# A change to a kernel

A Trainium2 kernel in raw Bass. Each change is traced through the code before it is run; then its result is given, and at the end why.

## The inputs

The reference program's inputs, by name, type and shape:

~~~text
x: float32 [16, 64, 256]
ctx_512: float32 [16, 64, 64]
L0_xattn_Wq: float32 [2048, 256]
L0_xattn_w_kc_q: float32 [16, 128, 192]
L0_xattn_w_kc_kv: float32 [16, 128, 64]
L0_xattn_W_qr: float32 [16, 192, 64]
L0_xattn_W_kr: float32 [16, 64, 64]
L0_xattn_Wo: float32 [256, 2048]
L0_ffn_router_w: float32 [16, 256]
L0_ffn_expert_bias: float32 [16]
L0_ffn_gate_proj: float32 [16, 256, 224]
L0_ffn_up_proj: float32 [16, 256, 224]
L0_ffn_down_proj: float32 [16, 224, 256]
~~~

## The kernel

This version passes the check below. Parts that the changes do not touch are left out, as marked.

~~~python
from contextlib import ExitStack
import numpy as np
import concourse.bass as bass
from concourse import mybir
F32 = mybir.dt.float32
F16 = mybir.dt.float16
I32 = mybir.dt.int32
U32 = mybir.dt.uint32
ALU = mybir.AluOpType
ACT = mybir.ActivationFunctionType
AX = mybir.AxisListType
P = 128
B, S, D = 16, 64, 256
L, DC = 64, 64
H, K, CQ, R = 16, 128, 192, 64
E, F, TOPK = 16, 224, 4
T = B * S // P
IC = D // P
FH = F // 2
NP = H // 2
EPS = 1e-5
XR = D + E
NT = (B * S * TOPK - E) // P + E
UN = 4
AHEAD = 3
BEHIND = 2
NG = -(-(NT + 1) // UN)
NOWHERE = 8192
C_IDN, C_ROPE_C, C_ROPE_S, C_HALF, C_IOTA, C_STEP, C_UPTO, C_G, C_TRI, C_END = (
    int(v) for v in np.cumsum([0, P, DC, DC, 2, P, T, E * E, 1, P]))
def build(nc, x, ctxd, const, wqrT, wkrT, kcqT_a, kcqT_b, wq, kckv, woT, rwT, bias, wgu, wd, out):
    with ExitStack() as es:
        def sb(name, shape, dt=F32):
            return es.enter_context(nc.sbuf_tensor(name, shape, dt))
        def sem(name):
            return es.enter_context(nc.semaphore(name))
        X = sb("X", [P, T, D])
        XN = sb("XN", [P, T, D])
        XNT = sb("XNT", [P, IC, T * P])
        KVD = sb("KVD", [P, B, DC])
        CN = sb("CN", [P, C_END])
        IDN = CN[:, C_IDN:C_IDN + P]
        RC = CN[:, C_ROPE_C:C_ROPE_C + DC]
        RS = CN[:, C_ROPE_S:C_ROPE_S + DC]
        HALF = CN[:, C_HALF:C_HALF + 2]
        IOTA = CN[:, C_IOTA:C_IOTA + E]
        IOTAP = CN[:, C_IOTA:C_IOTA + P]
        STEP = CN[:, C_STEP:C_STEP + T]
        UPTO = CN[:, C_UPTO:C_UPTO + E * E].rearrange("p (e f) -> p e f", e=E)
        GCOL = CN[:, C_G:C_G + 1]
        KR = sb("KR", [P, B, DC])
        KVT = sb("KVT", [P, B, L])
        BD = sb("BD", [P, 2, P])
        QREG = sb("QREG", [P, H * CQ])
        WQR = QREG[0:R, :].rearrange("p (h q) -> p h q", h=H)
        WKR = sb("WKR", [R, H, DC])
        WORK = sb("WORK", [P, 2 * H * K])
        KCA = WORK[:, 0:H * K].rearrange("p (h k) -> p h k", h=H)
        KCB = WORK[0:CQ - P, H * K:].rearrange("p (h k) -> p h k", h=H)
        STAGE = sb("STAGE", [P, 2 * H * D])
        WQ = STAGE[:, 0:H * D].rearrange("p (h i) -> p h i", h=H)
        WO = STAGE[:, H * D:].rearrange("p (h i) -> p h i", h=H)
        WD = STAGE[0:FH, :].rearrange("p (e c i) -> p e c i", e=E, c=2)
        KCKV = sb("KCKV", [P, H, DC])
        CA = sb("CA", [P, H, DC])
        CB = sb("CB", [CQ - P, H, DC])
        EK = sb("EK", [P, H, DC])
        M = sb("M", [P, IC, H, DC])
        N = sb("N", [P, NP, D])
        EKT = XNT[:, 1, 0:4 * P].rearrange("p (u q k) -> p u q k", u=2, q=2)
        KT1 = XNT[:, 0, :].rearrange("p (b d) -> p b d", d=DC)
        MT2 = N[:, 4:8, :].rearrange("p (u q) i -> p u q i", u=2)
        GQ = QREG[:, 0:NP * P].rearrange("p (q n) -> p q n", q=NP)
        KVS = QREG[:, NP * P:NP * P + 2 * L].rearrange("p (b l) -> p b l", b=2)
        PR = WORK[:, 0:1024].rearrange("p (b q l) -> p b q l", b=2, q=NP)
        PT = WORK[:, 1024:2048].rearrange("p (b n) -> p b n", b=2)
        CT = WORK[:, 2048:3072].rearrange("p (q n) -> p q n", q=NP)
        NM = sb("NM", [P, 2, NP])
        SM = sb("SM", [P, 2, NP])
        RI = sb("RI", [P, 2, NP])
        ST6 = sb("ST6", [P, T, 6])
        MV = sb("MV", [P, T, 2])
        VE = sb("VE", [P, T])
        RSTD = sb("RSTD", [P, T])
# ... lines 85 to 88 left out
        MH = sb("MH", [P, 1])
        XE = sb("XE", [P, XR])
        XN2 = XE[:, 0:D]
        XN2C = sb("XN2C", [P, IC, P])
        RW = sb("RW", [P, IC, E])
        BI = sb("BI", [P, E])
        LG = sb("LG", [P, E])
# ... lines 96 to 102 left out
        OH = sb("OH", [P, TOPK, E])
        OW = sb("OW", [P, TOPK, E])
        OR = sb("OR", [P, TOPK, E])
        MT = sb("MT", [P, E], F16)
        IOTAH = sb("IOTAH", [P, P], F16)
        TRI = sb("TRI", [P, P], F16)
        ONES = sb("ONES", [P, P], F16)
        RUN = sb("RUN", [P, E])
        RK = sb("RK", [P, E])
# ... lines 112 to 117 left out
        TOK = sb("TOK", [P, 1])
        OHS = sb("OHS", [P, TOPK, P], F16)
        VEJ = sb("VEJ", [P, TOPK, P], F16)
        CMP = sb("CMP", [P, E, T])
        TE = sb("TE", [P, E])
        TR = sb("TR", [P, E])
        CUM = sb("CUM", [P, E, E])
        CI = sb("CI", [P, E])
        FL = sb("FL", [P, 2, E])
        EG = sb("EG", [P, 4])
        TAB = sb("TAB", [1, P], I32)
        INVT = WORK[:, 0:P]
        OHC = WORK[:, P:2 * P]
        OHCT = WORK[:, 2 * P:3 * P]
        INVZ = sb("INVZ", [P, NT])
        SLOT = sb("SLOT", [P, NG * UN + AHEAD + BEHIND, 2], U32)
        IDX = sb("IDX", [P, UN, 2], U32)
        XG = XN[:, 0:5, :].rearrange("p t i -> p (t i)")[:, 0:UN * XR].rearrange("p (u i) -> p u i", u=UN)
        XGT = XN[:, 5:7, :].rearrange("p t (c n) -> p t c n", c=IC)
        YW = WORK[:, 0:UN * D].rearrange("p (u i) -> p u i", u=UN)
        WC = sb("WC", [P, UN])
        ZERO = sb("ZERO", [P, D])
        WGU = sb("WGU", [P, E, IC, 2 * F])
        SG = WORK[:, 3072:3072 + 2 * F].rearrange("p (b f) -> p b f", b=2)
        AC = WORK[:, 3584:3584 + 2 * F].rearrange("p (b f) -> p b f", b=2)
        ACT_T = CA[0:FH, :, :].rearrange("p h d -> p (h d)")[:, 0:4 * P].rearrange("p (b c n) -> p b c n", b=2, c=2)
        bank = [es.enter_context(nc.psum_tensor(f"bank{i}", [P, 512], F32)) for i in range(8)]
        ld = {n: sem(f"ld_{n}") for n in ("x", "kv", "const", "qr", "kc0", "kc1", "wq0", "wq1", "kckv", "wo0", "wo1",
                                          "router", "wgu", "wd")}
        setup = sem("setup")
        ln_stats, ln_aggr, ln_eps, ln_rstd, ln_done = (sem(n) for n in ("ln_stats", "ln_aggr", "ln_eps", "ln_rstd", "ln_done"))
        ropa, ropc = sem("rope_products"), sem("rope_done")
        xt_done, xt_evac = sem("xt_done"), sem("xt_evac")
        kvt_done, kvt_evac = sem("kvt_done"), sem("kvt_evac")
        mt2_done, mt2_evac = sem("mt2_done"), sem("mt2_evac")
        c_done, c_evac = sem("c_done"), sem("c_evac")
        kt_done, kt_evac = sem("kt_done"), sem("kt_evac")
        ek_done, ek_evac = sem("ek_done"), sem("ek_evac")
        m_done, m_evac = sem("m_done"), sem("m_evac")
        n_done, n_evac = sem("n_done"), sem("n_evac")
# ... lines 158 to 179 left out
        rows = nc.dram_tensor("rows", (B * S, XR), F32, kind="Internal").ap()
        odd = nc.dram_tensor("odd", (B * S, D), F32, kind="Internal").ap()
# ... lines 182 to 185 left out
        def no_tile(t):
            return isinstance(t, int) and not 0 <= t < T
# ... lines 188 to 200 left out
        def _(sp):
            def heads(name, g, *transfers):
                h = slice(8 * g, 8 * g + 8)
                for dst, src in transfers:
                    sp.dma_start(dst[:, h, :], src[:, h, :]).then_inc(ld[f"{name}{g}"], 16)
            sp.dma_start(KCKV[:, :, :], kckv).then_inc(ld["kckv"], 16)
            heads("wo", 0, (WO, woT))
            sp.dma_start(WQR[:, :, :], wqrT).then_inc(ld["qr"], 16)
            sp.dma_start(WKR[:, :, :], wkrT).then_inc(ld["qr"], 16)
            heads("kc", 0, (KCA, kcqT_a), (KCB, kcqT_b))
            heads("wq", 0, (WQ, wq))
            sp.dma_start(CN[:, :], const).then_inc(ld["const"], 16)
            sp.dma_start(X[:, :, :], x).then_inc(ld["x"], 16)
            heads("kc", 1, (KCA, kcqT_a), (KCB, kcqT_b))
            sp.dma_start(KVD[:, :, :], ctxd).then_inc(ld["kv"], 16)
            heads("wq", 1, (WQ, wq))
            heads("wo", 1, (WO, woT))
            sp.dma_start(RW[:, :, :], rwT).then_inc(ld["router"], 16)
            sp.dma_start(BI[:, :], bias).then_inc(ld["router"], 16)
            sp.dma_start(WGU[:, :, :, :], wgu).then_inc(ld["wgu"], 16)
            sp.wait_ge(m_done, 4)
            sp.wait_ge(n_done, 4)
            sp.dma_start(WD, wd).then_inc(ld["wd"], 16)
            sp.wait_ge(setup, 2)
            sp.dma_start(odd.rearrange("(t p) i -> p t i", p=P), ZERO[:, :].unsqueeze(1).to_broadcast([P, T, D])).then_inc(zeroed, 16)
            def store(t):
                if not no_tile(t):
                    sp.wait_ge(x1_done, t + 1)
                    sp.dma_start(out[bass.ts(t, P), :], X[:, bass.ds(t, 1), :].rearrange("p a i -> p (a i)")).then_inc(x1_stored, 16)
                    sp.wait_ge(l2_done, t + 1)
                    sp.dma_start(rows[bass.ts(t, P), 0:D], XE[:, 0:D]).then_inc(row_stored, 16)
                if not no_tile(t - 1):
                    sp.wait_ge(wt_done, t)
                    sp.dma_start(rows[bass.ts(t - 1, P), D:XR], XE[:, D:XR]).then_inc(weight_stored, 16)
            store(0)
            with sp.Fori(1, T) as t:
                store(t)
            store(T)
        @block.gpsimd
        def _(gp):
            gp.memset(MH[:, :], -0.5).then_inc(setup, 1)
            gp.memset(ZERO[:, :], 0.0).then_inc(setup, 1)
            gp.wait_ge(setup, 2)
            gp.wait_ge(ln_eps, 1)
            gp.tensor_tensor(RSTD[:, :], VE[:, :], MH[:, :].to_broadcast([P, T]), ALU.pow).then_inc(ln_rstd, 1)
            gp.wait_ge(ropc, 1)
            def rows_twice(t):
                if no_tile(t):
                    return
                if positive(t):
                    gp.wait_ge(ctx_done, 2 * t)
                gp.tensor_tensor(BD[:, :, :].rearrange("p b (c d) -> p b c d", c=2),
                                 KR[:, bass.ds(2 * t, 2), :].unsqueeze(2).to_broadcast([P, 2, 2, DC]),
                                 HALF[:, :].unsqueeze(1).unsqueeze(3).to_broadcast([P, 2, 2, DC]),
                                 ALU.mult).then_inc(bd_ready, 1)
            def keys(t):
                if no_tile(t):
                    return
                if positive(t):
                    gp.wait_ge(s_done, 2 * t)
                gp.tensor_copy(KVS[:, :, :], KVT[:, bass.ds(2 * t, 2), :]).then_inc(keys_ready, 1)
            def rstd2(t):
                if no_tile(t):
                    return
                gp.wait_ge(l2_eps, t + 1)
                gp.tensor_tensor(RSTD2[:, :], VE2[:, :], MH[:, :], ALU.pow).then_inc(l2_rstd, 1)
            def step(i):
                rows_twice(i)
                rstd2(i - 1)
                keys(i + 1)
            gp.wait_ge(c_done, 4)
            gp.wait_ge(kvt_evac, 5)
# ... lines 273 to 329 left out
        def _(act):
            def evac(dst, src):
                return act.activation(dst, src, ACT.Copy)
            def rotated(g):
                h = slice(4 * g, 4 * g + 4)
                act.wait_ge(c_done, g + 1)
                evac(CA[:, h, :], bank[g % 2][:, 0:256].rearrange("p (h d) -> p h d", h=4)).then_inc(c_evac, 1)
                evac(CB[:, h, :], bank[g % 2][0:CQ - P, 256:512].rearrange("p (h d) -> p h d", h=4)).then_inc(c_evac, 1)
            def compressed(g):
                act.wait_ge(kt_done, g + 1)
                if g >= 2:
                    act.wait_ge(ek_done, g - 1)
                evac(EKT[:, g % 2, :, :], bank[2 + g % 2][:, 0:256].rearrange("p (q k) -> p q k", q=2)).then_inc(kt_evac, 1)
            def compressed_turned(g):
                act.wait_ge(ek_done, g + 1)
                evac(EK[:, 4 * g:4 * g + 4, :],
                     bank[2 + g % 2][:, 256:512].rearrange("p (h d) -> p h d", h=4)).then_inc(ek_evac, 1)
            def absorbed(g):
                act.wait_ge(mt2_done, g + 1)
                if g >= 2:
                    act.wait_ge(m_done, g - 1)
                evac(MT2[:, g % 2, :, :], bank[4 + g % 2][:, :].rearrange("p (q i) -> p q i", q=2)).then_inc(mt2_evac, 1)
            def turned(g):
                act.wait_ge(m_done, g + 1)
                evac(M[:, :, 4 * g:4 * g + 4, :],
                     bank[6 + g % 2][:, :].rearrange("p (c h d) -> p c h d", c=IC, h=4)).then_inc(m_evac, 1)
            for g in range(6):
                if g < 4:
                    rotated(g)
                if 2 <= g < 6:
                    compressed_turned(g - 2)
                if 1 <= g < 5:
                    compressed(g - 1)
                if 2 <= g < 6:
                    absorbed(g - 2)
                if 3 <= g < 6:
                    turned(g - 3)
            for lo, q, b, n in ((0, 0, 0, 8), (64, 0, 1, 8), (0, 1, 8, 8), (64, 1, 9, 7), (64, 1, 0, 1)):
                o = 0 if n > 1 else 7
                act.wait_ge(kvt_done, q + 1)
                evac(KVT[lo:lo + 64, b:b + n, :],
                     bank[q][lo:lo + 64, o * L:(o + n) * L].rearrange("p (b l) -> p b l", b=n)).then_inc(kvt_evac, 1)
            for q in range(4):
                act.wait_ge(xt_done, q + 1)
                evac(XNT[:, :, 2 * q * P:(2 * q + 2) * P],
                     bank[2 + q][:, :].rearrange("p (c n) -> p c n", c=IC)).then_inc(xt_evac, 1)
                if q == 0:
                    turned(3)
            act.wait_ge(setup, 2)
            def queries(t, g):
                if no_tile(t):
                    return
                act.wait_ge(g_done, 2 * t + g + 1)
                if positive(t):
                    act.wait_ge(s_done, 2 * t)
                evac(GQ[:, 4 * g:4 * g + 4, :], bank[g][:, :].rearrange("p (q n) -> p q n", q=4)).then_inc(g_evac, 1)
            def exp(t, b):
                if no_tile(t):
# ... lines 388 to 423 left out
            def step(i):
                xt2(i - 2)
                exp(i, 0)
                top(i - 2)
                exp(i, 1)
                pt(i, 0)
                queries(i + 1, 0)
                latent(i, 0)
                pt(i, 1)
                queries(i + 1, 1)
                latent(i, 1)
# ... lines 435 to 495 left out
        def _(dve):
            def output_weights(j):
                dve.wait_ge(n_done, j + 1)
                dve.tensor_copy(N[:, 2 * j:2 * j + 2, :],
                                bank[(6, 7, 4, 5)[j]][:, :].rearrange("p (h o) -> p h o", h=2)).then_inc(n_evac, 1)
            output_weights(0)
            output_weights(1)
            dve.wait_ge(ld["x"], 16)
            for t in range(T):
                dve.bn_stats(ST6[:, t, :], X[:, t, :]).then_inc(ln_stats, 1)
            for t in range(T):
                dve.wait_ge(ln_stats, t + 1)
                dve.bn_aggr(MV[:, t, :], ST6[:, t, :]).then_inc(ln_aggr, 1)
            dve.wait_ge(ln_aggr, T)
            dve.tensor_scalar(VE[:, :], MV[:, :, 1], EPS, None, ALU.add).then_inc(ln_eps, 1)
            dve.wait_ge(ld["kv"], 16)
            dve.wait_ge(ld["const"], 16)
            hd = DC // 2
            for lo in (0, hd):
                src = hd - lo
                dve.tensor_tensor(KT1[:, :, lo:lo + hd], KVD[:, :, src:src + hd],
                                  RS[:, lo:lo + hd].unsqueeze(1).to_broadcast([P, B, hd]), ALU.mult).then_inc(ropa, 1)
            dve.tensor_tensor(KR[:, :, :], KVD[:, :, :], RC[:, :].unsqueeze(1).to_broadcast([P, B, DC]),
                              ALU.mult).then_inc(ropa, 1)
            dve.wait_ge(ropa, 3)
            dve.tensor_tensor(KR[:, :, :], KR[:, :, :], KT1[:, :, :], ALU.add).then_inc(ropc, 1)
            dve.wait_ge(ln_rstd, 1)
            for t in range(T):
                dve.tensor_scalar(XN[:, t, :], X[:, t, :], MV[:, t, 0:1], RSTD[:, t:t + 1],
                                  ALU.subtract, ALU.mult).then_inc(ln_done, 1)
            dve.wait_ge(setup, 2)
            def maximum(t, b):
                if no_tile(t):
                    return
                dve.wait_ge(s_done, 2 * t + b + 1)
                dve.tensor_reduce(NM[:, b, :], bank[2 + b][:, :].rearrange("p (q l) -> p q l", q=NP), AX.X, ALU.max,
                                  negate=True).then_inc(max_done, 1)
            def norm(t, b):
                if no_tile(t):
                    return
                u = 2 * t + b
                dve.wait_ge(exp_done, NP * (u + 1))
                dve.reciprocal(RI[:, b, :], SM[:, b, :]).then_inc(rcp_done, 1)
                dve.wait_ge(rcp_done, u + 1)
                dve.tensor_tensor(PR[:, b, :, :], PR[:, b, :, :], RI[:, b, :].unsqueeze(2).to_broadcast([P, NP, L]),
                                  ALU.mult).then_inc(norm_done, 1)
# ... lines 542 to 544 left out
            def residual(t):
                if no_tile(t):
                    return
                dve.wait_ge(out_done, t + 1)
                xt = X[:, bass.ds(t, 1), :].rearrange("p a i -> p (a i)")
                dve.tensor_tensor(xt, bank[6][:, 0:D], xt, ALU.add).then_inc(x1_done, 1)
                wait_alone(x1_done, t + 1)
                dve.bn_stats(ST62[:, :], xt).then_inc(l2_stats, 1)
                wait_alone(l2_stats, t + 1)
                dve.bn_aggr(MV2[:, :], ST62[:, :]).then_inc(l2_aggr, 1)
                dve.wait_ge(l2_aggr, t + 1)
                dve.tensor_scalar(VE2[:, :], MV2[:, 1:2], EPS, None, ALU.add).then_inc(l2_eps, 1)
# ... lines 557 to 639 left out
            def rank(t):
# ... lines 641 to 645 left out
                dve.wait_ge(ohs_done, 8 * t + 8)
                dve.tensor_scalar(TOK[:, :], TOK[:, :], float(P), None, ALU.add).then_inc(tok_done, 1)
            def step(i, first=False):
                rank(i - 3)
                maximum(i, 0)
                maximum(i, 1)
                if first:
                    output_weights(2)
                    output_weights(3)
                router(i - 2)
                norm(i, 0)
                residual(i - 1)
                norm(i, 1)
                norm2(i - 1)
                weights(i - 2)
                tally(i - 2)
            dve.tensor_copy(IOTAH[:, :], CN[:, C_IOTA:C_IOTA + P]).then_inc(casts, 1)
            dve.tensor_copy(TRI[:, :], CN[:, C_TRI:C_TRI + P]).then_inc(casts, 1)
            dve.memset(ONES[:, :], 1.0).then_inc(casts, 1)
# ... lines 665 to 770 left out
        def _(pe):
            def rotated(g):
                pe.wait_ge(ld["qr"], 32)
                if g >= 2:
                    pe.wait_ge(c_evac, 2 * g - 2)
                for h in range(4 * g, 4 * g + 4):
                    o = (h % 4) * DC
                    pe.matmul(bank[g % 2][:, o:o + DC], WQR[:, h, 0:P], WKR[:, h, :], start=True, stop=True)
                    last = pe.matmul(bank[g % 2][0:CQ - P, 256 + o:256 + o + DC], WQR[:, h, P:CQ], WKR[:, h, :],
                                     start=True, stop=True)
                last.then_inc(c_done, 1)
            def compressed(g):
                pe.wait_ge(ld[f"kc{g // 2}"], 32)
                pe.wait_ge(c_evac, 2 * g + 2)
                if g >= 2:
                    pe.wait_ge(ek_evac, g - 1)
                for q in range(2):
                    for stat, mov in ((CA, KCA), (CB, KCB)):
                        for h2 in range(2):
                            h = 4 * g + 2 * q + h2
                            last = pe.matmul(bank[2 + g % 2][64 * h2:64 * h2 + 64, q * P:(q + 1) * P], stat[:, h, :],
                                             mov[:, h, :], start=(stat is CA), stop=(stat is CB))
                last.then_inc(kt_done, 1)
            def compressed_turned(g):
                pe.wait_ge(ld["const"], 16)
                pe.wait_ge(kt_evac, g + 1)
                for q in range(2):
                    last = pe.transpose(bank[2 + g % 2][:, 256 + q * P:256 + (q + 1) * P], EKT[:, g % 2, q, :], IDN)
                last.then_inc(ek_done, 1)
            def absorbed(g):
                pe.wait_ge(ld[f"wq{g // 2}"], 16)
                pe.wait_ge(ek_evac, g + 1)
                if g >= 2:
                    pe.wait_ge(mt2_evac, g - 1)
                for h in range(4 * g, 4 * g + 4):
                    q, h2 = h % 4 // 2, h % 2
                    last = pe.matmul(bank[4 + g % 2][64 * h2:64 * h2 + 64, q * D:(q + 1) * D], EK[:, h, :], WQ[:, h, :],
                                     start=True, stop=True)
                last.then_inc(mt2_done, 1)
            def turned(g):
                pe.wait_ge(ld["const"], 16)
                pe.wait_ge(mt2_evac, g + 1)
                if g >= 2:
                    pe.wait_ge(m_evac, g - 1)
                else:
                    pe.wait_ge(n_evac, g + 1)
                for c in range(IC):
                    for q in range(2):
                        o = (2 * c + q) * P
                        last = pe.transpose(bank[6 + g % 2][:, o:o + P], MT2[:, g % 2, q, c * P:(c + 1) * P], IDN)
                last.then_inc(m_done, 1)
            def output_weights(j):
                pe.wait_ge(ld["kckv"], 16)
                pe.wait_ge(ld[f"wo{j // 2}"], 16)
                if j >= 2:
                    pe.wait_ge(xt_evac, 4)
                for p2 in range(2):
                    for h2 in range(2):
                        h = 4 * j + 2 * p2 + h2
                        last = pe.matmul(bank[(6, 7, 4, 5)[j]][64 * p2:64 * p2 + 64, h2 * D:(h2 + 1) * D], KCKV[:, h, :],
                                         WO[:, h, :], start=True, stop=True)
                last.then_inc(n_done, 1)
            output_weights(0)
            output_weights(1)
            for g in range(6):
                if g < 4:
                    rotated(g)
                if 2 <= g < 6:
                    compressed_turned(g - 2)
                if 1 <= g < 5:
                    compressed(g - 1)
                if 2 <= g < 6:
                    absorbed(g - 2)
                if 3 <= g < 6:
                    turned(g - 3)
            pe.wait_ge(ropc, 1)
            pe.wait_ge(c_evac, 8)
            for b in range(B):
                o = slice((b % 8) * L, (b % 8 + 1) * L)
                if b < B - 1:
                    last = pe.matmul(bank[b // 8][:, o], KR[0:64, b:b + 2, :].rearrange("p b d -> p (b d)"),
                                     IDN[0:64, 0:64], start=True, stop=True)
                else:
                    pe.matmul(bank[1][0:64, o], KR[0:64, b, :], IDN[0:64, 0:64], start=True, stop=True)
                    last = pe.matmul(bank[1][64:128, o], KR[64:128, 0, :], IDN[64:128, 64:128], start=True, stop=True)
                if b % 8 == 7:
                    last.then_inc(kvt_done, 1)
            pe.wait_ge(ek_evac, 4)
            pe.wait_ge(mt2_evac, 4)
            for t in range(T):
                pe.wait_ge(ln_done, t + 1)
                for c in range(IC):
                    last = pe.transpose(bank[2 + t // 2][:, c * 2 * P + (t % 2) * P:c * 2 * P + (t % 2 + 1) * P],
                                        XN[:, t, c * P:(c + 1) * P], IDN)
                if t % 2:
                    last.then_inc(xt_done, 1)
                if t == 1:
                    turned(3)
            def query(t, g, q):
                if no_tile(t):
                    return
                if q == 0 and positive(t):
                    pe.wait_ge(g_evac, 2 * t + g - 1)
                h = 8 * g + 2 * q
                for c in range(IC):
                    last = pe.matmul(bank[g][:, q * P:(q + 1) * P], M[:, c, h:h + 2, :].rearrange("p h d -> p (h d)"),
                                     XNT[:, c, bass.ts(t, P)], start=(c == 0), stop=(c == IC - 1))
                if q == 3:
                    last.then_inc(g_done, 1)
            def score(t, q):
# ... lines 881 to 889 left out
                if waits:
                    waits = [(s, n if isinstance(n, int) else pe.to_reg(n)) for s, n in waits]
                    pe.wait_ge(ld["qr"], 32)
                    for s, n in waits:
# ... lines 894 to 919 left out
            def project(t, q):
                if no_tile(t):
                    return
                if q == 0:
                    pe.wait_ge(ctx_evac, 2 * t + 2)
                    if positive(t):
                        pe.wait_ge(x1_done, t)
                m = pe.matmul(bank[6][:, 0:D], CT[:, q, :], N[:, q, :], start=(q == 0), stop=(q == NP - 1))
                if q == NP - 1:
                    m.then_inc(out_done, 1)
# ... lines 930 to 941 left out
            def logits(t):
                if no_tile(t):
                    return
                pe.wait_ge(xt2_evac, t + 1)
                for c in range(IC):
                    last = pe.matmul(bank[4][:, D:D + E], XN2C[:, c, :], RW[:, c, :], start=(c == 0), stop=(c == IC - 1))
                last.then_inc(lg_done, 1)
            def ranks(t):
                if no_tile(t):
                    return
                pe.wait_ge(mt_done, t + 1)
                pe.wait_ge(ctx_evac, latents(t + 1, 1))
                if positive(t):
                    pe.wait_ge(rk_read, t)
                pe.matmul(bank[5][:, 0:E], TRI[:, :], MT[:, :], start=True, stop=True)
                pe.matmul(bank[5][:, E:2 * E], ONES[:, :], MT[:, :], start=True, stop=True).then_inc(rk_done, 1)
# ... lines 958 to 966 left out
            def step(i, first=False):
# ... lines 968 to 971 left out
                if first:
                    output_weights(2)
                    output_weights(3)
# ... lines 975 to 987 left out
                attend(i, 1)
            pe.wait_ge(setup, 2)
            pe.wait_ge(ld["router"], 32)
            for g in range(2):
                pe.wait_ge(m_evac, 2 * g + 2)
                pe.wait_ge(xt_evac, 1)
                pe.wait_ge(kvt_evac, 5)
                for q in range(4):
# ... lines 996 to 1078 left out
_OUT = ((B, S, D), "float32")
def kernel(**inputs):
# ... lines 1081 to 1083 left out
    def w(name):
        return a["L0_xattn_" + name]
# ... lines 1086 to 1094 left out
    const = np.concatenate([np.eye(P, dtype=np.float32), np.concatenate([cos, cos]), np.concatenate([sin, sin]),
                            np.repeat(np.eye(2, dtype=np.float32), P // 2, axis=0),
                            np.tile(np.arange(P, dtype=np.float32), (P, 1)),
                            np.tile(np.arange(T, dtype=np.float32) * P, (P, 1)),
                            np.tile(upto.reshape(1, E * E), (P, 1)),
                            np.arange(P, dtype=np.float32).reshape(P, 1), ahead], axis=1)
    kvd = a["ctx_512"].transpose(1, 0, 2)
    arrays = {
# ... lines 1103 to 1105 left out
        "wqrT": w("W_qr").transpose(2, 0, 1),
        "wkrT": w("W_kr").transpose(2, 0, 1),
        "kcqT_a": w("w_kc_q").transpose(2, 0, 1)[:P],
        "kcqT_b": w("w_kc_q").transpose(2, 0, 1)[P:],
# ... lines 1110 to 1119 left out
    args = [nc.dram_tensor(k, v.shape, mybir.dt.from_np(v.dtype), kind="ExternalInput").ap() for k, v in arrays.items()]
    res = nc.dram_tensor("out", (B * S, D), F32, kind="ExternalOutput").ap()
# ... lines 1122 to 1125 left out
~~~

## The check

Each version is built for the chip and then run in the instruction-level simulator with its race detector on. The run must end, and the outputs must be finite and agree with the reference within bounds. A version can fail by a data race, a semaphore race, a deadlock, NaN or inf, wrong values, a read of memory that it has not written, or a refusal by the build. The simulator fills memory that was never written with NaN and refuses most reads of bytes that still belong to an earlier tile.

## Change 1, to the kernel above

~~~diff
--- before.py
+++ after.py
@@ -19,6 +19,7 @@
 FH = F // 2
 NP = H // 2
 EPS = 1e-5
+HALVES = (slice(0, 64), slice(64, 128))
 XR = D + E
 NT = (B * S * TOPK - E) // P + E
 UN = 4
@@ -28,7 +29,7 @@
 NOWHERE = 8192
 C_IDN, C_ROPE_C, C_ROPE_S, C_HALF, C_IOTA, C_STEP, C_UPTO, C_G, C_TRI, C_END = (
     int(v) for v in np.cumsum([0, P, DC, DC, 2, P, T, E * E, 1, P]))
-def build(nc, x, ctxd, const, wqrT, wkrT, kcqT_a, kcqT_b, wq, kckv, woT, rwT, bias, wgu, wd, out):
+def build(nc, x, ctxd, const, wqrp, wkrb, kcqT_a, kcqp_b, wq, kckv, woT, rwT, bias, wgu, wd, out):
     with ExitStack() as es:
         def sb(name, shape, dt=F32):
             return es.enter_context(nc.sbuf_tensor(name, shape, dt))
@@ -52,24 +53,22 @@
         KVT = sb("KVT", [P, B, L])
         BD = sb("BD", [P, 2, P])
         QREG = sb("QREG", [P, H * CQ])
-        WQR = QREG[0:R, :].rearrange("p (h q) -> p h q", h=H)
-        WKR = sb("WKR", [R, H, DC])
+        WQR = QREG[:, NP * CQ:].rearrange("p (q c) -> p q c", q=NP)
+        WKR = sb("WKR", [P, NP, P])
         WORK = sb("WORK", [P, 2 * H * K])
         KCA = WORK[:, 0:H * K].rearrange("p (h k) -> p h k", h=H)
-        KCB = WORK[0:CQ - P, H * K:].rearrange("p (h k) -> p h k", h=H)
+        KCB = WORK[:, H * K:H * K + NP * K].rearrange("p (q k) -> p q k", q=NP)
+        KT1 = WORK[:, H * K + NP * K:].rearrange("p (b d) -> p b d", d=DC)
         STAGE = sb("STAGE", [P, 2 * H * D])
         WQ = STAGE[:, 0:H * D].rearrange("p (h i) -> p h i", h=H)
         WO = STAGE[:, H * D:].rearrange("p (h i) -> p h i", h=H)
         WD = STAGE[0:FH, :].rearrange("p (e c i) -> p e c i", e=E, c=2)
         KCKV = sb("KCKV", [P, H, DC])
         CA = sb("CA", [P, H, DC])
-        CB = sb("CB", [CQ - P, H, DC])
+        CB = sb("CB", [P, NP, 2, DC])
         EK = sb("EK", [P, H, DC])
         M = sb("M", [P, IC, H, DC])
         N = sb("N", [P, NP, D])
-        EKT = XNT[:, 1, 0:4 * P].rearrange("p (u q k) -> p u q k", u=2, q=2)
-        KT1 = XNT[:, 0, :].rearrange("p (b d) -> p b d", d=DC)
-        MT2 = N[:, 4:8, :].rearrange("p (u q) i -> p u q i", u=2)
         GQ = QREG[:, 0:NP * P].rearrange("p (q n) -> p q n", q=NP)
         KVS = QREG[:, NP * P:NP * P + 2 * L].rearrange("p (b l) -> p b l", b=2)
         PR = WORK[:, 0:1024].rearrange("p (b q l) -> p b q l", b=2, q=NP)
@@ -142,16 +141,14 @@
         AC = WORK[:, 3584:3584 + 2 * F].rearrange("p (b f) -> p b f", b=2)
         ACT_T = CA[0:FH, :, :].rearrange("p h d -> p (h d)")[:, 0:4 * P].rearrange("p (b c n) -> p b c n", b=2, c=2)
         bank = [es.enter_context(nc.psum_tensor(f"bank{i}", [P, 512], F32)) for i in range(8)]
-        ld = {n: sem(f"ld_{n}") for n in ("x", "kv", "const", "qr", "kc0", "kc1", "wq0", "wq1", "kckv", "wo0", "wo1",
-                                          "router", "wgu", "wd")}
+        ld = {n: sem(f"ld_{n}") for n in ("x0", "x1", "kv", "const", "qr0", "qr1", "kc0", "kc1", "wq0", "wq1", "wq2", "wq3",
+                                          "kckv", "wo0", "wo1", "router", "wgu", "wd")}
         setup = sem("setup")
         ln_stats, ln_aggr, ln_eps, ln_rstd, ln_done = (sem(n) for n in ("ln_stats", "ln_aggr", "ln_eps", "ln_rstd", "ln_done"))
         ropa, ropc = sem("rope_products"), sem("rope_done")
         xt_done, xt_evac = sem("xt_done"), sem("xt_evac")
         kvt_done, kvt_evac = sem("kvt_done"), sem("kvt_evac")
-        mt2_done, mt2_evac = sem("mt2_done"), sem("mt2_evac")
-        c_done, c_evac = sem("c_done"), sem("c_evac")
-        kt_done, kt_evac = sem("kt_done"), sem("kt_evac")
+        cb_zero, c_done, c_evac = sem("cb_zero"), sem("c_done"), sem("c_evac")
         ek_done, ek_evac = sem("ek_done"), sem("ek_evac")
         m_done, m_evac = sem("m_done"), sem("m_evac")
         n_done, n_evac = sem("n_done"), sem("n_evac")
@@ -199,22 +196,19 @@
         block = es.enter_context(nc.Block())
         @block.sync
         def _(sp):
-            def heads(name, g, *transfers):
-                h = slice(8 * g, 8 * g + 8)
-                for dst, src in transfers:
-                    sp.dma_start(dst[:, h, :], src[:, h, :]).then_inc(ld[f"{name}{g}"], 16)
+            def part(dst, src, g, n):
+                h = slice(n * g, n * g + n)
+                return sp.dma_start(dst[:, h, :], src[:, h, :])
+            for g in range(2):
+                part(WQR, wqrp, g, 4).then_inc(ld[f"qr{g}"], 16)
+            for g in range(2):
+                part(KCA, kcqT_a, g, 8).then_inc(ld[f"kc{g}"], 16)
+                part(KCB, kcqp_b, g, 4).then_inc(ld[f"kc{g}"], 16)
+            for g in range(4):
+                part(WQ, wq, g, 4).then_inc(ld[f"wq{g}"], 16)
             sp.dma_start(KCKV[:, :, :], kckv).then_inc(ld["kckv"], 16)
-            heads("wo", 0, (WO, woT))
-            sp.dma_start(WQR[:, :, :], wqrT).then_inc(ld["qr"], 16)
-            sp.dma_start(WKR[:, :, :], wkrT).then_inc(ld["qr"], 16)
-            heads("kc", 0, (KCA, kcqT_a), (KCB, kcqT_b))
-            heads("wq", 0, (WQ, wq))
-            sp.dma_start(CN[:, :], const).then_inc(ld["const"], 16)
-            sp.dma_start(X[:, :, :], x).then_inc(ld["x"], 16)
-            heads("kc", 1, (KCA, kcqT_a), (KCB, kcqT_b))
-            sp.dma_start(KVD[:, :, :], ctxd).then_inc(ld["kv"], 16)
-            heads("wq", 1, (WQ, wq))
-            heads("wo", 1, (WO, woT))
+            for g in range(2):
+                part(WO, woT, g, 8).then_inc(ld[f"wo{g}"], 16)
             sp.dma_start(RW[:, :, :], rwT).then_inc(ld["router"], 16)
             sp.dma_start(BI[:, :], bias).then_inc(ld["router"], 16)
             sp.dma_start(WGU[:, :, :, :], wgu).then_inc(ld["wgu"], 16)
@@ -238,11 +232,21 @@
             store(T)
         @block.gpsimd
         def _(gp):
+            gp.memset(ZERO[:, :], 0.0).then_inc(setup, 1)
             gp.memset(MH[:, :], -0.5).then_inc(setup, 1)
-            gp.memset(ZERO[:, :], 0.0).then_inc(setup, 1)
+            gp.memset(CB[:, :, :, :], 0.0).then_inc(cb_zero, 1)
             gp.wait_ge(setup, 2)
-            gp.wait_ge(ln_eps, 1)
-            gp.tensor_tensor(RSTD[:, :], VE[:, :], MH[:, :].to_broadcast([P, T]), ALU.pow).then_inc(ln_rstd, 1)
+            for u in range(2):
+                gp.wait_ge(ln_eps, u + 1)
+                h = slice(T // 2 * u, T // 2 * (u + 1))
+                gp.tensor_tensor(RSTD[:, h], VE[:, h], MH[:, :].to_broadcast([P, T // 2]), ALU.pow).then_inc(ln_rstd, 1)
+            gp.wait_ge(ld["kv"], 16)
+            gp.wait_ge(ld["const"], 16)
+            hd = DC // 2
+            for lo in (0, hd):
+                src = hd - lo
+                gp.tensor_tensor(KT1[:, :, lo:lo + hd], KVD[:, :, src:src + hd],
+                                 RS[:, lo:lo + hd].unsqueeze(1).to_broadcast([P, B, hd]), ALU.mult).then_inc(ropa, 1)
             gp.wait_ge(ropc, 1)
             def rows_twice(t):
                 if no_tile(t):
@@ -268,8 +272,7 @@
                 rows_twice(i)
                 rstd2(i - 1)
                 keys(i + 1)
-            gp.wait_ge(c_done, 4)
-            gp.wait_ge(kvt_evac, 5)
+            gp.wait_ge(kvt_evac, 2)
             keys(0)
             step(0)
             with gp.Fori(1, T - 1) as i:
@@ -330,51 +333,41 @@
         def _(act):
             def evac(dst, src):
                 return act.activation(dst, src, ACT.Copy)
+            def part(dst, src, g, n):
+                h = slice(n * g, n * g + n)
+                return act.dma_start(dst[:, h, :], src[:, h, :])
+            for g in range(2):
+                part(WKR, wkrb, g, 4).then_inc(ld[f"qr{g}"], 16)
+            for g in range(2):
+                part(X, x, g, 4).then_inc(ld[f"x{g}"], 16)
+            act.dma_start(CN[:, :], const).then_inc(ld["const"], 16)
+            act.dma_start(KVD[:, :, :], ctxd).then_inc(ld["kv"], 16)
             def rotated(g):
-                h = slice(4 * g, 4 * g + 4)
                 act.wait_ge(c_done, g + 1)
-                evac(CA[:, h, :], bank[g % 2][:, 0:256].rearrange("p (h d) -> p h d", h=4)).then_inc(c_evac, 1)
-                evac(CB[:, h, :], bank[g % 2][0:CQ - P, 256:512].rearrange("p (h d) -> p h d", h=4)).then_inc(c_evac, 1)
+                evac(CA[:, 4 * g:4 * g + 4, :], bank[g][:, 0:256].rearrange("p (h d) -> p h d", h=4)).then_inc(c_evac, 1)
+                act.wait_ge(cb_zero, 1)
+                for u, lo in enumerate(HALVES):
+                    evac(CB[lo, 2 * g:2 * g + 2, u, :],
+                         bank[g][lo, 2 * P:2 * P + 2 * DC].rearrange("p (q d) -> p q d", q=2)).then_inc(c_evac, 1)
             def compressed(g):
-                act.wait_ge(kt_done, g + 1)
-                if g >= 2:
-                    act.wait_ge(ek_done, g - 1)
-                evac(EKT[:, g % 2, :, :], bank[2 + g % 2][:, 0:256].rearrange("p (q k) -> p q k", q=2)).then_inc(kt_evac, 1)
-            def compressed_turned(g):
                 act.wait_ge(ek_done, g + 1)
                 evac(EK[:, 4 * g:4 * g + 4, :],
-                     bank[2 + g % 2][:, 256:512].rearrange("p (h d) -> p h d", h=4)).then_inc(ek_evac, 1)
+                     bank[4 + g][:, 0:256].rearrange("p (h d) -> p h d", h=4)).then_inc(ek_evac, 1)
             def absorbed(g):
-                act.wait_ge(mt2_done, g + 1)
-                if g >= 2:
-                    act.wait_ge(m_done, g - 1)
-                evac(MT2[:, g % 2, :, :], bank[4 + g % 2][:, :].rearrange("p (q i) -> p q i", q=2)).then_inc(mt2_evac, 1)
-            def turned(g):
                 act.wait_ge(m_done, g + 1)
                 evac(M[:, :, 4 * g:4 * g + 4, :],
-                     bank[6 + g % 2][:, :].rearrange("p (c h d) -> p c h d", c=IC, h=4)).then_inc(m_evac, 1)
-            for g in range(6):
-                if g < 4:
-                    rotated(g)
-                if 2 <= g < 6:
-                    compressed_turned(g - 2)
-                if 1 <= g < 5:
-                    compressed(g - 1)
-                if 2 <= g < 6:
-                    absorbed(g - 2)
-                if 3 <= g < 6:
-                    turned(g - 3)
-            for lo, q, b, n in ((0, 0, 0, 8), (64, 0, 1, 8), (0, 1, 8, 8), (64, 1, 9, 7), (64, 1, 0, 1)):
-                o = 0 if n > 1 else 7
-                act.wait_ge(kvt_done, q + 1)
-                evac(KVT[lo:lo + 64, b:b + n, :],
-                     bank[q][lo:lo + 64, o * L:(o + n) * L].rearrange("p (b l) -> p b l", b=n)).then_inc(kvt_evac, 1)
-            for q in range(4):
-                act.wait_ge(xt_done, q + 1)
-                evac(XNT[:, :, 2 * q * P:(2 * q + 2) * P],
-                     bank[2 + q][:, :].rearrange("p (c n) -> p c n", c=IC)).then_inc(xt_evac, 1)
-                if q == 0:
-                    turned(3)
+                     bank[g][:, :].rearrange("p (c h d) -> p c h d", c=IC, h=4)).then_inc(m_evac, 1)
+            def inputs(g):
+                act.wait_ge(xt_done, g + 1)
+                evac(XNT[:, :, 2 * g * P:(2 * g + 2) * P],
+                     bank[4 + g][:, :].rearrange("p (c n) -> p c n", c=IC)).then_inc(xt_evac, 1)
+            for g in range(4):
+                rotated(g)
+            for g in range(4):
+                compressed(g)
+            for g in range(4):
+                absorbed(g)
+                inputs(g)
             act.wait_ge(setup, 2)
             def queries(t, g):
                 if no_tile(t):
@@ -498,31 +491,34 @@
                 dve.wait_ge(n_done, j + 1)
                 dve.tensor_copy(N[:, 2 * j:2 * j + 2, :],
                                 bank[(6, 7, 4, 5)[j]][:, :].rearrange("p (h o) -> p h o", h=2)).then_inc(n_evac, 1)
-            output_weights(0)
-            output_weights(1)
-            dve.wait_ge(ld["x"], 16)
-            for t in range(T):
-                dve.bn_stats(ST6[:, t, :], X[:, t, :]).then_inc(ln_stats, 1)
-            for t in range(T):
-                dve.wait_ge(ln_stats, t + 1)
-                dve.bn_aggr(MV[:, t, :], ST6[:, t, :]).then_inc(ln_aggr, 1)
-            dve.wait_ge(ln_aggr, T)
-            dve.tensor_scalar(VE[:, :], MV[:, :, 1], EPS, None, ALU.add).then_inc(ln_eps, 1)
+            for u in range(2):
+                half = range(T // 2 * u, T // 2 * (u + 1))
+                dve.wait_ge(ld[f"x{u}"], 16)
+                for t in half:
+                    dve.bn_stats(ST6[:, t, :], X[:, t, :]).then_inc(ln_stats, 1)
+                for t in half:
+                    dve.wait_ge(ln_stats, t + 1)
+                    dve.bn_aggr(MV[:, t, :], ST6[:, t, :]).then_inc(ln_aggr, 1)
+                dve.wait_ge(ln_aggr, T // 2 * (u + 1))
+                dve.tensor_scalar(VE[:, half.start:half.stop], MV[:, half.start:half.stop, 1], EPS, None,
+                                  ALU.add).then_inc(ln_eps, 1)
+            def normalize(u):
+                dve.wait_ge(ln_rstd, u + 1)
+                for t in range(T // 2 * u, T // 2 * (u + 1)):
+                    dve.tensor_scalar(XN[:, t, :], X[:, t, :], MV[:, t, 0:1], RSTD[:, t:t + 1],
+                                      ALU.subtract, ALU.mult).then_inc(ln_done, 1)
+            normalize(0)
             dve.wait_ge(ld["kv"], 16)
             dve.wait_ge(ld["const"], 16)
-            hd = DC // 2
-            for lo in (0, hd):
-                src = hd - lo
-                dve.tensor_tensor(KT1[:, :, lo:lo + hd], KVD[:, :, src:src + hd],
-                                  RS[:, lo:lo + hd].unsqueeze(1).to_broadcast([P, B, hd]), ALU.mult).then_inc(ropa, 1)
             dve.tensor_tensor(KR[:, :, :], KVD[:, :, :], RC[:, :].unsqueeze(1).to_broadcast([P, B, DC]),
                               ALU.mult).then_inc(ropa, 1)
             dve.wait_ge(ropa, 3)
             dve.tensor_tensor(KR[:, :, :], KR[:, :, :], KT1[:, :, :], ALU.add).then_inc(ropc, 1)
-            dve.wait_ge(ln_rstd, 1)
-            for t in range(T):
-                dve.tensor_scalar(XN[:, t, :], X[:, t, :], MV[:, t, 0:1], RSTD[:, t:t + 1],
-                                  ALU.subtract, ALU.mult).then_inc(ln_done, 1)
+            normalize(1)
+            dve.wait_ge(kvt_done, 1)
+            for v in range(2):
+                dve.tensor_copy(KVT[:, :, :].rearrange("p (c v) l -> p v c l", v=2)[:, v, :, :],
+                                bank[4 + v][:, :].rearrange("p (c l) -> p c l", c=B // 2)).then_inc(kvt_evac, 1)
             dve.wait_ge(setup, 2)
             def maximum(t, b):
                 if no_tile(t):
@@ -650,8 +646,8 @@
                 maximum(i, 0)
                 maximum(i, 1)
                 if first:
-                    output_weights(2)
-                    output_weights(3)
+                    for j in range(4):
+                        output_weights(j)
                 router(i - 2)
                 norm(i, 0)
                 residual(i - 1)
@@ -770,102 +766,78 @@
         @block.tensor
         def _(pe):
             def rotated(g):
-                pe.wait_ge(ld["qr"], 32)
-                if g >= 2:
-                    pe.wait_ge(c_evac, 2 * g - 2)
-                for h in range(4 * g, 4 * g + 4):
-                    o = (h % 4) * DC
-                    pe.matmul(bank[g % 2][:, o:o + DC], WQR[:, h, 0:P], WKR[:, h, :], start=True, stop=True)
-                    last = pe.matmul(bank[g % 2][0:CQ - P, 256 + o:256 + o + DC], WQR[:, h, P:CQ], WKR[:, h, :],
-                                     start=True, stop=True)
+                pe.wait_ge(ld[f"qr{g // 2}"], 32)
+                for q in range(2 * g, 2 * g + 2):
+                    o = (q % 2) * P
+                    for u in HALVES:
+                        pe.matmul(bank[g][u, o:o + P], WQR[:, q, u], WKR[:, q, :], start=True, stop=True)
+                    o = 2 * P + (q % 2) * DC
+                    for u in HALVES:
+                        last = pe.matmul(bank[g][u, o:o + DC], WQR[:, q, P:CQ], WKR[:, q, u], start=True, stop=True)
                 last.then_inc(c_done, 1)
             def compressed(g):
                 pe.wait_ge(ld[f"kc{g // 2}"], 32)
-                pe.wait_ge(c_evac, 2 * g + 2)
-                if g >= 2:
-                    pe.wait_ge(ek_evac, g - 1)
-                for q in range(2):
-                    for stat, mov in ((CA, KCA), (CB, KCB)):
-                        for h2 in range(2):
-                            h = 4 * g + 2 * q + h2
-                            last = pe.matmul(bank[2 + g % 2][64 * h2:64 * h2 + 64, q * P:(q + 1) * P], stat[:, h, :],
-                                             mov[:, h, :], start=(stat is CA), stop=(stat is CB))
-                last.then_inc(kt_done, 1)
-            def compressed_turned(g):
-                pe.wait_ge(ld["const"], 16)
-                pe.wait_ge(kt_evac, g + 1)
-                for q in range(2):
-                    last = pe.transpose(bank[2 + g % 2][:, 256 + q * P:256 + (q + 1) * P], EKT[:, g % 2, q, :], IDN)
+                pe.wait_ge(c_evac, 3 * g + 3)
+                for q in range(2 * g, 2 * g + 2):
+                    o = (q % 2) * P
+                    for v in range(2):
+                        to = slice(o + v * DC, o + (v + 1) * DC)
+                        for u in HALVES:
+                            pe.matmul(bank[4 + g][u, to], KCB[:, q, u], CB[:, q, v, :], start=True, stop=False)
+                        for u in HALVES:
+                            last = pe.matmul(bank[4 + g][u, to], KCA[:, 2 * q + v, u], CA[:, 2 * q + v, :],
+                                             start=False, stop=True)
                 last.then_inc(ek_done, 1)
             def absorbed(g):
-                pe.wait_ge(ld[f"wq{g // 2}"], 16)
+                pe.wait_ge(ld[f"wq{g}"], 16)
                 pe.wait_ge(ek_evac, g + 1)
-                if g >= 2:
-                    pe.wait_ge(mt2_evac, g - 1)
                 for h in range(4 * g, 4 * g + 4):
-                    q, h2 = h % 4 // 2, h % 2
-                    last = pe.matmul(bank[4 + g % 2][64 * h2:64 * h2 + 64, q * D:(q + 1) * D], EK[:, h, :], WQ[:, h, :],
-                                     start=True, stop=True)
-                last.then_inc(mt2_done, 1)
-            def turned(g):
+                    for c in range(IC):
+                        o = (4 * c + h % 4) * DC
+                        for u in HALVES:
+                            last = pe.matmul(bank[g][u, o:o + DC], WQ[:, h, c * P + u.start:c * P + u.stop], EK[:, h, :],
+                                             start=True, stop=True)
+                last.then_inc(m_done, 1)
+            def inputs(g):
                 pe.wait_ge(ld["const"], 16)
-                pe.wait_ge(mt2_evac, g + 1)
-                if g >= 2:
-                    pe.wait_ge(m_evac, g - 1)
-                else:
-                    pe.wait_ge(n_evac, g + 1)
-                for c in range(IC):
-                    for q in range(2):
-                        o = (2 * c + q) * P
-                        last = pe.transpose(bank[6 + g % 2][:, o:o + P], MT2[:, g % 2, q, c * P:(c + 1) * P], IDN)
-                last.then_inc(m_done, 1)
+                pe.wait_ge(ek_evac, g + 1)
+                pe.wait_ge(ln_done, 2 * g + 2)
+                for t in (2 * g, 2 * g + 1):
+                    for c in range(IC):
+                        o = c * 2 * P + (t % 2) * P
+                        last = pe.transpose(bank[4 + g][:, o:o + P], XN[:, t, c * P:(c + 1) * P], IDN)
+                last.then_inc(xt_done, 1)
+            def contexts():
+                pe.wait_ge(ropc, 1)
+                pe.wait_ge(xt_evac, 2)
+                for b in range(B):
+                    rows = HALVES[b % 2]
+                    for u in HALVES:
+                        last = pe.matmul(bank[4 + b % 2][u, (b // 2) * L:(b // 2 + 1) * L], KR[rows, b, :], IDN[rows, rows],
+                                         start=True, stop=True)
+                last.then_inc(kvt_done, 1)
             def output_weights(j):
                 pe.wait_ge(ld["kckv"], 16)
                 pe.wait_ge(ld[f"wo{j // 2}"], 16)
-                if j >= 2:
-                    pe.wait_ge(xt_evac, 4)
-                for p2 in range(2):
-                    for h2 in range(2):
+                pe.wait_ge(xt_evac, 4)
+                pe.wait_ge(kvt_evac, 2)
+                for h2 in range(2):
+                    for p2 in range(2):
                         h = 4 * j + 2 * p2 + h2
                         last = pe.matmul(bank[(6, 7, 4, 5)[j]][64 * p2:64 * p2 + 64, h2 * D:(h2 + 1) * D], KCKV[:, h, :],
                                          WO[:, h, :], start=True, stop=True)
                 last.then_inc(n_done, 1)
-            output_weights(0)
-            output_weights(1)
-            for g in range(6):
-                if g < 4:
-                    rotated(g)
-                if 2 <= g < 6:
-                    compressed_turned(g - 2)
-                if 1 <= g < 5:
-                    compressed(g - 1)
-                if 2 <= g < 6:
-                    absorbed(g - 2)
-                if 3 <= g < 6:
-                    turned(g - 3)
-            pe.wait_ge(ropc, 1)
-            pe.wait_ge(c_evac, 8)
-            for b in range(B):
-                o = slice((b % 8) * L, (b % 8 + 1) * L)
-                if b < B - 1:
-                    last = pe.matmul(bank[b // 8][:, o], KR[0:64, b:b + 2, :].rearrange("p b d -> p (b d)"),
-                                     IDN[0:64, 0:64], start=True, stop=True)
-                else:
-                    pe.matmul(bank[1][0:64, o], KR[0:64, b, :], IDN[0:64, 0:64], start=True, stop=True)
-                    last = pe.matmul(bank[1][64:128, o], KR[64:128, 0, :], IDN[64:128, 64:128], start=True, stop=True)
-                if b % 8 == 7:
-                    last.then_inc(kvt_done, 1)
-            pe.wait_ge(ek_evac, 4)
-            pe.wait_ge(mt2_evac, 4)
-            for t in range(T):
-                pe.wait_ge(ln_done, t + 1)
-                for c in range(IC):
-                    last = pe.transpose(bank[2 + t // 2][:, c * 2 * P + (t % 2) * P:c * 2 * P + (t % 2 + 1) * P],
-                                        XN[:, t, c * P:(c + 1) * P], IDN)
-                if t % 2:
-                    last.then_inc(xt_done, 1)
-                if t == 1:
-                    turned(3)
+            pe.wait_ge(setup, 1)
+            for _ in range(7):
+                pe.matmul(bank[7][:, 0:D], ZERO[:, 0:P], ZERO[:, :], start=True, stop=True)
+            for g in range(4):
+                rotated(g)
+            for g in range(4):
+                compressed(g)
+            for g in range(4):
+                absorbed(g)
+                inputs(g)
+            contexts()
             def query(t, g, q):
                 if no_tile(t):
                     return
@@ -889,7 +861,7 @@
                     waits.append((keys_ready, t + 1))
                 if waits:
                     waits = [(s, n if isinstance(n, int) else pe.to_reg(n)) for s, n in waits]
-                    pe.wait_ge(ld["qr"], 32)
+                    pe.wait_ge(ld["qr0"], 32)
                     for s, n in waits:
                         pe.wait_ge(s, n)
                 for b in range(2):
@@ -970,8 +942,8 @@
                     score(i, q)
                 logits(i - 2)
                 if first:
-                    output_weights(2)
-                    output_weights(3)
+                    for j in range(4):
+                        output_weights(j)
                 for q in range(NP):
                     project(i - 1, q)
                 ranks(i - 2)
@@ -991,7 +963,6 @@
             for g in range(2):
                 pe.wait_ge(m_evac, 2 * g + 2)
                 pe.wait_ge(xt_evac, 1)
-                pe.wait_ge(kvt_evac, 5)
                 for q in range(4):
                     query(0, g, q)
             for i in range(4):
@@ -1099,14 +1070,17 @@
                             np.tile(upto.reshape(1, E * E), (P, 1)),
                             np.arange(P, dtype=np.float32).reshape(P, 1), ahead], axis=1)
     kvd = a["ctx_512"].transpose(1, 0, 2)
+    wkrb = np.zeros((2, R, NP, 2, DC), np.float32)
+    for v in range(2):
+        wkrb[v, :, :, v, :] = w("W_kr")[v::2].transpose(2, 0, 1)
     arrays = {
         "x": a["x"].reshape(T, P, D).transpose(1, 0, 2),
         "ctxd": np.concatenate([kvd, kvd], axis=0),
         "const": const,
-        "wqrT": w("W_qr").transpose(2, 0, 1),
-        "wkrT": w("W_kr").transpose(2, 0, 1),
+        "wqrp": w("W_qr").reshape(NP, 2, CQ, R).transpose(1, 3, 0, 2).reshape(P, NP, CQ),
+        "wkrb": wkrb.reshape(P, NP, P),
         "kcqT_a": w("w_kc_q").transpose(2, 0, 1)[:P],
-        "kcqT_b": w("w_kc_q").transpose(2, 0, 1)[P:],
+        "kcqp_b": w("w_kc_q")[:, :, P:].reshape(NP, 2, K, CQ - P).transpose(1, 3, 0, 2).reshape(P, NP, K),
         "wq": w("Wq").reshape(H, K, D).transpose(1, 0, 2),
         "kckv": w("w_kc_kv").transpose(1, 0, 2),
         "woT": w("Wo").reshape(D, H, K).transpose(2, 1, 0),
~~~

### Trace

1. The diff, in order.
- `HALVES` is added; `build` takes `wqrp`, `wkrb`, `kcqp_b` in place of three arrays.
- Views: `WQR` moves to QREG columns 1536:3072; `WKR` and `CB` get new shapes; `KCB` becomes WORK 2048:3072 and `KT1` WORK 3072:4096; `EKT` and `MT2` vanish.
- Semaphores: `ld` is split for x, qr, wq; `mt2_*` and `kt_*` go; `cb_zero` is new.
- SP: loads are reordered. Pool: `ZERO` is cleared first, `CB` is cleared, RSTD runs in halves, rope products move here, the `c_done` wait goes.
- ACT: it issues some loads; `rotated`, `compressed`, `absorbed`, `inputs` use banks g and 4+g.
- DVE: LayerNorm in halves, KVT copies, four `output_weights` in the first step.
- PE: new setup phases, seven warm-up matmuls, `contexts`, all `output_weights` in the first step. Host: new packings.

2. Space. `WKR` goes from 16·64 to 8·128 floats per partition, 4096 bytes both times. `CB` goes from 16·64 to 8·2·64, also 4096. No growth.

3. Host packings. `wqrp` puts (v, r) on partitions, with head 2q+v at pair q. `wkrb[v, :, :, v, :]` is block diagonal, zero elsewhere. `WQR[:, q, u]` against `WKR[:, q, :]` therefore gives rows c of half u and columns (v, d). For g=1, q=2,3 land at columns 0 and 128, and `CA[:, 4:8, :]` reads heads 4,5,6,7 in that order. The rest, c=128:192, multiplies `WKR[:, q, u]`: half 0 receives head 2q, half 1 head 2q+1, at 256 and 320. ACT copies them to `CB[lo, 2g:2g+2, u, :]` on the same partitions. The argument order of `arrays` matches `build`.

4. Does `CB` hold unwritten bytes when PE reads it? `CB[:, q, v, :]` spans 128 partitions, half of which no evacuation writes. `gp.memset(CB[:, :, :, :], 0.0).then_inc(cb_zero, 1)` writes all of it, and `act.wait_ge(cb_zero, 1)` precedes both evacuations. PE waits `c_evac, 3 * g + 3`: three increments per group (one CA, two CB), so 3, 6, 9, 12 exactly. The zeros also reach PE through that chain.

5. Accumulation in `compressed`. At g=0, q=0, v=0: start=True into bank 4 partitions 0:64, then 64:128, columns 0:64; then two start=False into the same places. The Trainium skill's PSUM page says a first matmul clears bits over the bank and the quadrants written. Would the second start clear the first's bits? It writes quadrants 2 and 3, the first 0 and 1, so no. The next v starts after both groups have ended, and clearing leaves data alone. `KCB[:, q, u]` rows (v, c) meet only block v of `CB`; `KCA` adds c below 128. The result has k on partitions, matching `EK[k, h, d]` without the old transpose.

6. `absorbed(g)` writes bank g, last read by `rotated` on ACT; PE has already waited c_evac 3g+3. Columns (4c + h%4)·64 fill 0:512, and the evacuation reads `(c h d)`. Stationary is `WQ` at i = c·128 + u, moving `EK`: M[i, h, d] is right. `ld["wq{g}"]` reaches 16 with its four heads.

7. `inputs(g)` writes bank 4+g after `ek_evac, g + 1`, so ACT's EK read is over. ln_done must reach 2, 4, 6, 8. `normalize(0)` supplies 4 and `normalize(1)` the rest; DVE performs both before `dve.wait_ge(kvt_done, 1)`. Does the rope wait between them cycle? DVE waits ropa 3: two from Pool, one from itself. Pool needs only ln_eps 1 and 2, already issued by DVE, and loads. No cycle.

8. Semaphores with two sources. `ropa` totals 3 and is waited on only at 3, so both engines must have finished. `ld["qr0"]` takes 16 from SP's load and 16 from ACT's, and 32 needs both; likewise kc0 needs two loads. ln_aggr is waited on at 4 before the second half issues, then at 8. `pe.wait_ge(setup, 1)`: could MH's increment meet it first? The GPSIMD page says each core finishes its share of one instruction before the next, so `ZERO`, now issued first, completes first.

9. LayerNorm halves. `VE[:, h]` is written by DVE and read by Pool after `ln_eps, u + 1`; RSTD returns under `ln_rstd, u + 1`. MV is read after ln_aggr 8. Slices 0:4 and 4:8 agree.

10. `KT1` in WORK 3072:4096 does not meet `KCB` (2048:3072) or `KCA` (0:2048). Pool writes it and DVE reads it after ropa 3. The later `SG` and `AC` belong to the experts, after `ropc`. `GQ` and `KVS` lie in QREG 0:1152, below 1536, so dropping `gp.wait_ge(c_done, 4)` exposes nothing printed.

11. `contexts`. b=0 uses rows 0:64 into bank 4, b=1 rows 64:128 into bank 5, b=14 and 15 at column 448. The PSUM page warns that different row tiles must not write one bank × quadrant together. Here the row half follows b%2 and so does the bank, so bank 4 sees only the upper tile. `ctxd` repeats the context in both halves, so either serves. Banks 4 and 5 were drained: `pe.wait_ge(xt_evac, 2)`. DVE's copy maps b = 2c+v to `KVT`, both partition halves, as the five old copies did. `keys` waits `kvt_evac, 2`.

12. Removed PE wait `kvt_evac, 5` before `query`. `query` reads M and XNT only, under m_evac 2g+2 and xt_evac 1 for tiles 0 and 1. m_evac 4 at g=1 also frees banks 2 and 3 for scores. Later tiles come after `output_weights`, which waits xt_evac 4. The keys reach `score` under `keys_ready`.

13. Four `output_weights` in the first step. PE: scores, then banks 6, 7, 4, 5, under `xt_evac, 4` and `kvt_evac, 2`, so all four are drained. DVE reads them after two `maximum` calls that need only the scores already issued: no cycle. Is bank 6 or 7 rewritten before DVE drains it? `project(0)` comes in the next step behind `ctx_evac, 2`. DVE issues `norm(0, 0)` after all four copies, and the attention that follows consumes normalised weights. The exact waits in `attend`, `turn` and `latent` are left out and not guessed. The removed `MT2` no longer shares N, so late writes to N clobber nothing. SP's `n_done, 4` was already met in the first step, and PE's first step waits on nothing SP sends afterwards.

14. Warm-up: zeros into bank 7, columns 0:256, on PE ahead of `compressed(3)`, which restarts every column it uses with start=True. `rows` inside `contexts` is local, so the DRAM `rows` survives. Operands are legal: ACT-issued plain loads, Pool touches SBUF only, DVE copies fp32 from PSUM.

15. Forecast: no fault follows from the printed lines. The riskiest access is reuse of banks 4 to 7 by the moved `output_weights`, closed on entry by `pe.wait_ge(xt_evac, 4)` and `pe.wait_ge(kvt_evac, 2)`. On exit it rests on DVE's order before `norm`, with the consumer's lines left out. A pass is expected.

Verdict before the run: it passes the check (chance of passing: 86 in 100).

### Result

The version passed the check. It also gave the right result on a Trainium2 chip.

## Why change 1 passed

A near version was refused by the build:

~~~text
AssertionError: matmul: the stationary operand (lhsT) lowers to [[1024, 128], [0, 2], [1, 64]], which must be a [K, M] pattern with exactly one free dimension (got 3 dims including the partition dim); slice or rearrange lhsT so its free dims merge (the compiler back end: "RHS AP can only have one free dimension")
  line 1099, in kernel: build(nc, *args, res)
  line 766, in build: @block.tensor
  line 842, in _: contexts(g - 1)
  line 817, in contexts: last = pe.transpose(bank[4 + g % 3][:, o:o + P],
~~~

From that version to this one (the hunks that bear on the fault; 3 others are left out):

~~~diff
--- before.py
+++ after.py
@@ -516,8 +516,8 @@
             dve.tensor_tensor(KR[:, :, :], KR[:, :, :], KT1[:, :, :], ALU.add).then_inc(ropc, 1)
             normalize(1)
-            for g in range(4):
-                dve.wait_ge(kvt_done, g + 1)
-                dve.tensor_copy(KVT[:, 4 * g:4 * g + 4, :],
-                                bank[4 + g % 3][:, :].rearrange("p (b v l) -> p b v l", b=4, v=2)[:, :, 0, :]).then_inc(kvt_evac, 1)
+            dve.wait_ge(kvt_done, 1)
+            for v in range(2):
+                dve.tensor_copy(KVT[:, :, :].rearrange("p (c v) l -> p v c l", v=2)[:, v, :, :],
+                                bank[4 + v][:, :].rearrange("p (c l) -> p c l", c=B // 2)).then_inc(kvt_evac, 1)
             dve.wait_ge(setup, 2)
             def maximum(t, b):
@@ -808,13 +808,12 @@
                         last = pe.transpose(bank[4 + g][:, o:o + P], XN[:, t, c * P:(c + 1) * P], IDN)
                 last.then_inc(xt_done, 1)
-            def contexts(g):
+            def contexts():
                 pe.wait_ge(ropc, 1)
-                pe.wait_ge(xt_evac, g % 3 + 1)
-                if g >= 3:
-                    pe.wait_ge(kvt_evac, g - 2)
-                for b in range(4 * g, 4 * g + 4):
-                    o = (b % 4) * P
-                    last = pe.transpose(bank[4 + g % 3][:, o:o + P],
-                                        KR[:, b, :].unsqueeze(1).to_broadcast([P, 2, DC]), IDN)
+                pe.wait_ge(xt_evac, 2)
+                for b in range(B):
+                    rows = HALVES[b % 2]
+                    for u in HALVES:
+                        last = pe.matmul(bank[4 + b % 2][u, (b // 2) * L:(b // 2 + 1) * L], KR[rows, b, :], IDN[rows, rows],
+                                         start=True, stop=True)
                 last.then_inc(kvt_done, 1)
             def output_weights(j):
@@ -839,7 +838,5 @@
                 absorbed(g)
                 inputs(g)
-                if g:
-                    contexts(g - 1)
-            contexts(3)
+            contexts()
             def query(t, g, q):
                 if no_tile(t):
~~~

The place that could most easily have broken is `contexts`, which replaces the old turn of `KR` into `KVT`. The stationary operand must reach both output halves and stay a plain pattern. `KR[rows, b, :]` gives 64 rows and one free run of 64, and the inner loop `for u in HALVES` issues the matmul twice, once for each partition half.

The near version obtained both halves with one `pe.transpose` of `KR[:, b, :].unsqueeze(1).to_broadcast([P, 2, DC])`. `KR` has 16·64 = 1024 floats in a row, so this is the message's `[[1024, 128], [0, 2], [1, 64]]`. A step of 0 with count 2 cannot merge with the run of 64. The rule, exactly one free dimension in lhsT, comes from the message.

The split adds a second risk: stationary rows 0:64 and 64:128 are different row tiles. The Trainium skill's PSUM page says such tiles must not write one bank and quadrant together. `bank[4 + b % 2]` with `HALVES[b % 2]` gives each row tile its own bank, and `pe.wait_ge(xt_evac, 2)` has both banks drained. DVE's copy with `v` puts b = 2c + v back in place. The near version's other edits were not run past the refusal.

The trace in hindsight. The forecast was right. Step 11 decided it: row half and bank both follow b%2, and `xt_evac, 2` covers banks 4 and 5. No step's conclusion is false, but step 9's "MV is read after ln_aggr 8" does not hold for the first `VE` instruction: it reads `MV` after ln_aggr 4, which covers its four tiles. The recounts hold: c_evac 3 to 12, WORK 3072:4096 for `KT1`, QREG 0:1152 for `GQ` and `KVS`, ropa 3.

Step 14's "Operands are legal" does not test the one-free-dimension rule for stationary operands, the rule the near version met. Step 13 rested on left-out consumer lines for the exit from banks 4 to 7, and step 8 on an inference about Pool completion order. The simulator and chip runs found no fault in either.

To carry over. When a change gives a PE matmul or transpose a new stationary operand, write out its lowered pattern and check that its free dimensions merge into one, since a broadcast of step 0 beside another run does not. If the operand is split over row halves instead, check that the two halves do not write one PSUM bank and quadrant together.
